# A change to a kernel

A Trainium2 kernel in raw Bass. Each change is traced through the code before it is run; then its result is given, and at the end why.

## The inputs

The reference program's inputs, by name, type and shape:

~~~text
x: float32 [6250, 256]
src: int32 [100000]
dst: int32 [100000]
L0_gnn_W: float32 [256, 256]
L0_gnn_att_src: float32 [8, 32]
L0_gnn_att_dst: float32 [8, 32]
L0_gnn_bias: float32 [256]
L0_mix_wq: float32 [256, 256]
L0_mix_bq: float32 [256]
L0_mix_wk: float32 [256, 256]
L0_mix_bk: float32 [256]
L0_mix_wv: float32 [256, 256]
L0_mix_bv: float32 [256]
L0_mix_wo: float32 [256, 256]
L0_mix_bo: float32 [256]
L0_ffn_Wr: float32 [256, 8]
L0_ffn_br: float32 [8]
L0_ffn_W1: float32 [8, 256, 512]
L0_ffn_b1: float32 [8, 512]
L0_ffn_W2: float32 [8, 512, 256]
L0_ffn_b2: float32 [8, 256]
L0_ffn_gamma: float32 [256]
L0_ffn_beta: float32 [256]
~~~

## The kernel

This version passes the check below. Parts that the changes do not touch are left out, as marked.

~~~python
from contextlib import ExitStack
import concourse.bass as bass
from concourse import mybir
F32 = mybir.dt.float32
I32 = mybir.dt.int32
BF16 = mybir.dt.bfloat16
ALU = mybir.AluOpType
ACT = mybir.ActivationFunctionType
AX_X = mybir.AxisListType.X
P = 128
N, D = 6250, 256
HEADS, FH = 8, 32
EDGES = 100000
EXPERTS, HIDDEN, TOPK = 8, 512, 2
LN_EPS = 1e-5
NORM_EPS = 1e-6
SLOPE = 0.2
# ... lines 18 to 24 stand in the diff
LAST = N - (NT - 1) * P
ROW = D + HEADS
C = D // P
HW = D + 2 * HEADS
QUAD = 4
# ... lines 30 to 42 left out
PAIRS = NT // 2
FJ = HIDDEN // P
EJ = TOPK * FJ
PAD_DST = NP - 1
assert STEPS == BODIES * BODY and NT % 16 == 1 and BODIES >= 2 * PAIRS + 4 and CL % 16 == 0
def gps_layer(nc, x, src, dst, gW, g_as, g_ad, g_bias, wq, bq, wk, bk, wv, bv, wo, bo, Wr, br, W1, b1, W2, b2,
              gamma, beta, out, table, src_pad, dst_pad, asrc_tab, smax_tab, xn_d, xa_d, dst_rows, spread):
    with ExitStack() as ctx:
        def sb(name, shape, dt=F32):
            return ctx.enter_context(nc.sbuf_tensor(name, shape, dt))
        def sem(name):
            return ctx.enter_context(nc.semaphore(name))
        bank = [ctx.enter_context(nc.psum_tensor(f"bank{i}", [P, 512], F32)) for i in range(8)]
        xT = sb("xT", [P, C * NP])
        xTv = xT[:].rearrange("p (c n) -> p c n", c=C)
        acc = sb("acc", [P, NT * ROW])
        accx = acc[:, 0:NT * D].rearrange("p (n f) -> p n f", f=D)
        accv = acc[:].rearrange("p (n f) -> p n f", f=ROW)
        aa = sb("aa", [P, NT * 24])
        aav = aa[:].rearrange("p (n k) -> p n k", k=24)
        mr = sb("mr", [P, NT * 2])
        mrv = mr[:].rearrange("p (n k) -> p n k", k=2)
        ident = sb("ident", [P, P])
        iota_f = sb("iota_f", [P, P])
        ones = sb("ones", [P, P])
        zeros = sb("zeros", [P, D])
        headmask = sb("headmask", [P, P])
        kbmask = sb("kbmask", [P, C, HEADS])
        wg = sb("wg", [P, C, HW])
        wqs, wks, wvs, wos = (sb(n, [P, C, D]) for n in ("wqs", "wks", "wvs", "wos"))
        bks, bvs, bos, gbs, bsum = (sb(n, [1, D]) for n in ("bks", "bvs", "bos", "gbs", "bsum"))
        brs = sb("brs", [1, EXPERTS])
        bqs = sb("bqs", [P, C])
        gam = sb("gam", [P, D])
        bet = sb("bet", [P, D])
        wrs = sb("wrs", [P, C, EXPERTS])
        brow_aa = sb("brow_aa", [1, SW], I32)
        brow_acc = sb("brow_acc", [1, SW], I32)
        dl = sb("dl", [P, SW])
        srci = sb("srci", [P, SW], I32)
        idx = sb("idx", [P, BODY], I32)
        kb = sb("kb", [P, C, HEADS])
        m_sb = sb("m_sb", [P, C, D])
# ... lines 86 to 93 stand in the diff
        at = [0]
        def area(size, parts=P, ints=False):
            a = at[0]
            at[0] += size
            assert at[0] <= WORK, at[0]
            return (worki if ints else work)[0:parts, a:a + size]
        ld_i, ld_f = area(WHOLE, 1, True), area(WHOLE, 1)
        before, stepk, moved = area(WHOLE, NB), area(SW, NB), area(SW, NB)
        kcol, bcol, tcol, tcol_i = area(SC), area(SC), area(SC), area(SC, ints=True)
# ... lines 103 to 105 left out
        rows_i = area(2 * SW, ints=True).rearrange("p (k c e) -> p k c e", k=2, c=SC)
# ... lines 107 to 109 left out
        mv = [area(16).rearrange("p (t k) -> p t k", k=2) for _ in range(2)]
        rstd = [area(8) for _ in range(2)]
        attb = area(2 * D).rearrange("p (k f) -> p k f", k=2)
        xs = [area(D) for _ in range(2)]
        xts = [area(D).rearrange("p (c n) -> p c n", c=C) for _ in range(2)]
# ... lines 115 to 117 left out
        sm = area(NT * HEADS).rearrange("p (n k) -> p n k", k=HEADS)
        at[0] = 0
        gath = area(BODY * ROW).rearrange("p (t f) -> p t f", f=ROW)
        oh = [area(QUAD * P).rearrange("p (t d) -> p t d", t=QUAD) for _ in range(4)]
        oht = [area(QUAD * P).rearrange("p (t e) -> p t e", t=QUAD) for _ in range(2)]
        away = [area(QUAD * P).rearrange("p (t d) -> p t d", t=QUAD) for _ in range(2)]
        dlr = area(BODY * P // 2).bitcast(BF16).rearrange("p (t e) -> p t e", t=BODY)
        et, el = area(QUAD * HEADS).rearrange("p (t k) -> p t k", t=QUAD), area(QUAD * HEADS).rearrange("p (t k) -> p t k", t=QUAD)
        eu = [area(QUAD * HEADS).rearrange("p (t k) -> p t k", t=QUAD) for _ in range(2)]
        ev = area(QUAD * HEADS).rearrange("p (t k) -> p t k", t=QUAD)
# ... lines 128 to 130 left out
        xr, xo = area(2 * D).rearrange("p (t f) -> p t f", f=D), area(2 * D).rearrange("p (t f) -> p t f", f=D)
        rq, rq2, rqx = area(16), area(16), area(2 * D)
        kvg, ksum = area(C * D).rearrange("p (m f) -> p m f", m=C), area(C)
        gT, kvm, ksr = area(C * D), area(C * P).rearrange("p (m f) -> p m f", m=C), area(D, 1)
        at[0] = 0
# ... lines 136 to 144 stand in the diff
        b2s = area(TOPK * D).rearrange("p (e f) -> p e f", e=TOPK)
        b2w = dl[:, 2 * D:3 * D]
        hT = area(EJ * 4 * P).rearrange("p (k n) -> p k n", k=EJ)
        zt, ot = ([area(D) for _ in range(2)] for _ in range(2))
        yb = [dl[:, D * k:D * k + D] for k in range(2)]
        st3, mv3 = area(6), area(2)
        const, ld, pads, padded, wts, w_att = (sem(n) for n in ("const", "ld", "pads", "padded", "weights", "w_att"))
        setup_dve, setup_pe, rows_got, watt = (sem(n) for n in ("setup_dve", "setup_pe", "rows_got", "watt"))
        x_in, x_rest = [sem(f"x_in{i}") for i in range(2)], sem("x_rest")
        rstd_made, rstd2_made, rstd3_made = (sem(n) for n in ("rstd_made", "rstd2_made", "rstd3_made"))
        stat, xs_made, xn_made, xs_turned, xts_out, xts_kept = (sem(n) for n in ("stat", "xs_made", "xn_made", "xs_turned", "xts_out", "xts_kept"))
        h_made, ht_out, aa_kept, xn_stored = (sem(n) for n in ("h_made", "ht_out", "aa_kept", "xn_stored"))
        stored = [sem(f"table_stored{i}") for i in range(2)]
        rows_turned, srci_made, shift_dve, shift_pe, sm_ready, shift_ready = (sem(n) for n in ("rows_turned", "srci_made", "shift_dve", "shift_pe", "sm_ready", "shift_ready"))
        gen_dve, gen_pe, gen_pool, gen_dma, gen_copy, gen_copy2, gen_got, gen_put, gen_scan, gen_done = (
            sem(n) for n in ("gen_dve", "gen_pe", "gen_pool", "gen_dma", "gen_copy", "gen_copy2", "gen_got", "gen_put",
                             "gen_scan", "gen_done"))
        acc_zero, seeded = sem("acc_zero"), sem("seeded")
        idx_staged, oh_made, oht_made, ad_made, eu_made, eu_pos, p_made, weighed, summed, added = (
            sem(n) for n in ("idx_staged", "oh_made", "oht_made", "ad_made", "eu_made", "eu_pos", "p_made",
                             "weighed", "summed", "added"))
        e_dve, away_made, dlr_used, ksum_added, dlb_made, dst_rows_out = (sem(n) for n in ("e_dve", "away_made", "dlr_used", "ksum_added", "dlb_made", "dst_rows_out"))
        dlr_in = [sem(f"dlr_in{j}") for j in range(4)]
        got = [sem(f"gathered{i}") for i in range(BODY)]
        xg_in, kx_out, k_made, k_out, phi_made, g_made = (sem(n) for n in ("xg_in", "kx_out", "k_made", "k_out", "phi_made", "g_made"))
        m_dve, m_pe = sem("m_dve"), sem("m_pe")
# ... lines 171 to 179 stand in the diff
        def field(a, ints=False):
            return (acc[:].bitcast(I32) if ints else acc[:])[0:CH, CL * a:CL * a + CL]
        score = acc[0:CH, 0:CL * HEADS].rearrange("p (j k) -> p j k", k=HEADS)
        f_step, f_dst, i_src, i_dst, i_to = field(8), field(9), field(10, True), field(11, True), field(12, True)
        gx = acc[0:CH, CL * 13:CL * 13 + 16 * HEADS].rearrange("p (j k) -> p j k", k=HEADS)
        gi = acc[:].bitcast(I32)[0:CH, CL * 13 + 128:CL * 13 + 144]
        ends = acc[0:CH, CL * 13 + 144:CL * 13 + 168].rearrange("p (a k) -> p a k", k=HEADS)
# ... lines 187 to 189 left out
        erow = acc[0:HEADS, CL * 13 + 184:CL * 13 + 184 + 3 * CH].rearrange("p (a c) -> p a c", a=3)
        crow = acc[0:HEADS, CL * 13 + 520:CL * 13 + 520 + 3 * CH].rearrange("p (a c) -> p a c", a=3)
        FAR = 65536.0
        def exact_maxima_pool(pool):
# ... lines 194 to 199 left out
            with nc.allow_non_contiguous_dma(reason="one number for each chunk"):
                pool.dma_start(i_next[0:CH - 1, :], dst_flat.rearrange("(p j) -> p j", j=CL)[1:CH, 0:1]).then_inc(gen_dma, 16)
            for t in (asrc_tab, smax_tab):
                pool.dma_start(t.rearrange("(n p) f -> p n f", p=P), aav[:, :, 0:HEADS]).then_inc(gen_dma, 16)
            pool.wait_ge(gen_dma, 80)
            pool.sem_inc(gen_pool, 1)
            with pool.Fori(0, CL // 16) as i:
                pool.tensor_copy(gi, i_src[:, bass.ds(16 * i, 16)]).then_inc(gen_copy, 1)
                pool.wait_ge(gen_copy, 2 * i + 1)
                settle(pool)
                for j in range(16):
                    pool.indirect_dma_start(out=gx[:, j, :], out_offset=None, in_=asrc_tab[:, :],
                                            in_offset=bass.IndirectOffsetOnAxis(ap=gi[:, j:j + 1], axis=0)).then_inc(gen_got, 16)
                pool.wait_ge(gen_got, 256 * i + 256)
                pool.tensor_copy(score[:, bass.ds(16 * i, 16), :], gx).then_inc(gen_copy, 1)
                pool.wait_ge(gen_copy, 2 * i + 2)
                settle(pool)
            pool.sem_inc(gen_pool, 1)
            pool.wait_ge(gen_done, 1)
            with pool.Fori(0, CL // 16) as i:
                pool.tensor_copy(gi, i_to[:, bass.ds(16 * i, 16)]).then_inc(gen_copy2, 1)
                pool.tensor_copy(gx, score[:, bass.ds(16 * i, 16), :]).then_inc(gen_copy2, 1)
                pool.wait_ge(gen_copy2, 2 * i + 2)
                settle(pool)
                for j in range(16):
                    pool.indirect_dma_start(out=smax_tab[:, :], out_offset=bass.IndirectOffsetOnAxis(ap=gi[:, j:j + 1], axis=0),
                                            in_=gx[:, j, :], in_offset=None, bounds_check=NP - 1, oob_is_err=False).then_inc(gen_put, 16)
# ... lines 227 to 230 left out
        def exact_maxima_pe(pe):
            pe.wait_ge(gen_dve, 6)
            for a in range(3):
                last = pe.matmul(bank[0][0:HEADS, a * CH:a * CH + CH], ends[:, a, :], ident[0:CH, 0:CH], start=True, stop=True)
            last.then_inc(gen_pe, 1)
            pe.wait_ge(gen_dve, 12)
            pe.matmul(bank[1][0:CH, 0:HEADS], crow[:, 2, :], ident[0:HEADS, 0:HEADS], start=True, stop=True).then_inc(gen_pe, 1)
        def exact_maxima_dve(dve, linker):
            then = linker(gen_dve)
# ... lines 240 to 244 left out
            then(dve.scalar_tensor_tensor(out=i_to, in0=f_step, scalar=FAR, in1=f_dst, op0=ALU.mult, op1=ALU.add))
# ... lines 246 to 248 left out
            then(dve.tensor_copy(ends[:, 1, :], f_dst[:, CL - 1:CL].broadcast_to([CH, HEADS])))
            dve.tensor_copy(ends[:, 2, :], f_dst[:, 0:1].broadcast_to([CH, HEADS]))
            then(dve.tensor_scalar(f_step, f_step, LOW, None, ALU.mult))
            for k in range(HEADS):
                last = dve.tensor_tensor_scan(score[:, :, k], f_step, score[:, :, k], LOW, ALU.add, ALU.max)
# ... lines 254 to 257 left out
            then(dve.tensor_copy(erow, bank[0][0:HEADS, 0:3 * CH].rearrange("p (a c) -> p a c", a=3)))
# ... lines 259 to 274 left out
        settled = sem("settled")
        def settle(eng):
            eng.sem_inc(settled, 1)
        def blocks_of(engine, starts, width, k, n):
            return nc.values_load_multi_w_load_instructions(
                starts[0:1, bass.ds(k, n)], engines=[engine], min_val=0, max_val=NB * width,
                skip_runtime_bounds_check_because="a block is the sum of NB comparisons, times width")[1]
        def rows_of(t, i, n=1):
            return t[bass.ds(i * P, n * P), :].rearrange("(n p) f -> p n f", p=P)
        @block.sync
        def _(sp):
            with nc.allow_non_contiguous_dma(reason="the last destination of each edge tile"):
# ... lines 287 to 289 left out
            for k, (a, b) in enumerate(((src, src_pad), (dst, dst_pad))):
# ... lines 291 to 299 left out
            with nc.allow_non_contiguous_dma(reason="256 numbers"):
                sp.dma_start(bqs[:], bq.rearrange("(c p) -> p c", p=P)).then_inc(wts, 16)
            for k, (t, w) in enumerate(((gam, gamma), (bet, beta))):
                sp.dma_start(t[:], w.rearrange("(a f) -> a f", a=1).broadcast_to([P, D])).then_inc(out_stored[k], 16)
            for k, w in enumerate((g_as, g_ad)):
                sp.dma_start(attb[:, k, :], w.rearrange("(a h) f -> a (h f)", a=1).broadcast_to([P, D])).then_inc(stored[k], 16)
            sp.dma_start(accx[:, 16:NT - 1, :], rows_of(x, 16, NT - 17)).then_inc(x_rest, 16)
            sp.wait_ge(const, CONSTS)
            sp.dma_start(accx[0:LAST, NT - 1, :], x[(NT - 1) * P:N, :]).then_inc(x_rest, 16)
            def store(u, h):
                g = 2 * u + h
                sp.wait_ge(ht_out, 8 * (g + 1) + 2)
                sp.dma_start(rows_of(table, 8 * g, 8), ht[:, 8 * h:8 * h + 8, 0:ROW]).then_inc(stored[h], 16)
                sp.wait_ge(xn_made, 8 * (g + 1))
                sp.dma_start(rows_of(xn_d, 8 * g, 8), accx[:, bass.ds(8 * g, 8), :]).then_inc(xn_stored, 16)
            with sp.Fori(0, 3) as u:
# ... lines 316 to 318 left out
            sp.dma_start(table[(NT - 1) * P:NP, :], ht[:, 0, 0:ROW]).then_inc(stored[0], 16)
# ... lines 320 to 330 left out
            def att(r, w=2):
# ... lines 332 to 342 left out
                sp.sem_inc(xo_free, 1)
            with sp.Fori(0, PAIRS) as r:
                kv(r)
            kv(PAIRS, 1)
            with sp.Fori(0, PAIRS) as r:
                att(r)
            att(PAIRS, 1)
            def p2(r, q, w=2):
                sp.wait_ge(x1_made, r + 1)
                if w == 2:
                    sp.dma_start(xa[q], rows_of(xa_d, 2 * r, 2)).then_inc(xa_in[q], 16)
                else:
                    sp.dma_start(xa[q][:, 0, :], xa_d[(NT - 1) * P:NP, :]).then_inc(xa_in[q], 16)
            with sp.Fori(0, PAIRS // 2) as u:
# ... lines 357 to 362 stand in the diff
                    sp.dma_start(out[bass.ds((2 * u + q) * P, P), :], ot[q]).then_inc(out_stored[q], 16)
            sp.wait_ge(out_made, NT + 2)
            sp.dma_start(out[(NT - 1) * P:N, :], ot[0][0:LAST, :]).then_inc(out_stored[0], 16)
            sp.wait_ge(out_stored[0], 16 * (PAIRS + 2))
            sp.wait_ge(out_stored[1], 16 * (PAIRS + 1))
        @block.gpsimd
        def _(pool):
            n = [0]
            def link(ins):
                n[0] += 1
                ins.then_inc(const, 1)
                pool.wait_ge(const, n[0])
            pool.memset(pad_i[:, 0, :], 0).then_inc(pads, 1)
            pool.memset(pad_i[:, 1, :], PAD_DST).then_inc(pads, 1)
            link(pool.memset(ones[:], 1.0))
            pool.memset(half[:], -0.5)
            link(pool.memset(zeros[:], 0.0))
            link(pool.memset(ident[:], 0.0))
            link(pool.affine_select(out=ident[:], in_=ident[:], compare_op=ALU.not_equal, fill=1.0, base=0,
                                    pattern=[[-1, P]], channel_multiplier=1))
            link(pool.iota(place[:], [[0, 1]], base=0, channel_multiplier=1, allow_small_or_imprecise_dtypes=True))
            link(pool.iota(bnum, [[0, 1]], base=1, channel_multiplier=1, allow_small_or_imprecise_dtypes=True))
            link(pool.iota(bthr, [[0, 1]], base=P, channel_multiplier=P, allow_small_or_imprecise_dtypes=True))
            link(pool.iota(stepk, [[1, SW]], base=0, channel_multiplier=0, allow_small_or_imprecise_dtypes=True))
            link(pool.iota(kcol, [[P, SC]], base=0, channel_multiplier=1, allow_small_or_imprecise_dtypes=True))
            link(pool.iota(iota_f[:], [[1, P]], base=0, channel_multiplier=0, allow_small_or_imprecise_dtypes=True))
            link(pool.memset(headmask[:], 0.0))
            for k in range(P // FH):
                last = pool.memset(headmask[FH * k:FH * k + FH, FH * k:FH * k + FH], 1.0)
            link(last)
            link(pool.memset(kbmask[:], 0.0))
# ... lines 394 to 404 stand in the diff
            def deviation(g, h, width=8):
                pool.wait_ge(stat, 3 * g + 3)
                pool.tensor_tensor(rstd[h][:, 0:width], mv[h][:, 0:width, 1], half[:, 0:width], ALU.pow).then_inc(rstd_made, 1)
            for k, t in enumerate((dst_pad, src_pad)):
                deviation(k, k)
# ... lines 410 to 412 left out
                for c in range(SC):
                    pool.indirect_dma_start(out=rows_i[:, 1 - k, c, :], out_offset=None, in_=t[:, :],
                                            in_offset=bass.IndirectOffsetOnAxis(ap=tcol_i[:, c:c + 1], axis=0)).then_inc(rows_got, 16)
            pool.wait_ge(wts, 16 * WEIGHTS)
            pool.tensor_add(bsum[:], bos[:], gbs[:]).then_inc(const, 1)
            def keep(i, j):
                pool.wait_ge(ht_out, i + 1 + 2)
                pool.tensor_copy(aav[:, bass.ds(i, 1), 0:16], ht[:, j:j + 1, D:HW]).then_inc(aa_kept, 1)
            pool.sem_inc(aa_kept, 16)
            with pool.Fori(0, 2) as u:
# ... lines 423 to 433 left out
            general = pool.value_load(flag[0:1, 0:1], min_val=0, max_val=1)
            with pool.If(general):
                exact_maxima_pool(pool)
            pool.sem_inc(sm_ready, 1)
            pool.wait_ge(stored[0], 16 * 5)
            pool.wait_ge(stored[1], 16 * 4)
            def gathers(i):
                for j in range(BODY):
                    if j % QUAD == 0:
                        pool.wait_ge(idx_staged, 4 * i + j // QUAD + 1)
                        pool.wait_ge(summed, BODY * i + j + QUAD)
                        settle(pool)
                    pool.indirect_dma_start(out=gath[:, j, :], out_offset=None, in_=table[:, :],
# ... lines 447 to 470 stand in the diff
                pool.wait_ge(yb_made, i + 1)
                pool.tensor_add(yb[q], yb[q], b2w).then_inc(yb_full, 1)
                pool.wait_ge(z_dve, 3 * i + 3)
                pool.tensor_tensor(mv3[:, 1:2], mv3[:, 1:2], half[:, 0:1], ALU.pow).then_inc(rstd3_made, 1)
# ... lines 475 to 480 left out
                pool.tensor_add(ot[q], zt[q], accv[:, bass.ds(i, 1), 0:D].rearrange("p a f -> p (a f)")).then_inc(out_made, 1)
            pool.wait_ge(w2_scaled, 1)
            pool.sem_inc(out_made, 2)
            with pool.Fori(0, PAIRS) as u:
# ... lines 485 to 488 left out
        def _(act):
            act.sem_inc(xts_out, 2)
            act.sem_inc(xts_kept, 2)
            act.sem_inc(ht_out, 2)
# ... lines 493 to 496 left out
            def keep_turned(i, q):
                act.copy(xTv[:, :, bass.ds(i * P, P)], bank[q][:, 0:D].rearrange("p (c n) -> p c n", c=C)).then_inc(xts_kept, 1)
# ... lines 499 to 504 left out
            with act.Fori(0, 3) as u:
# ... lines 506 to 518 left out
            def load_dlr(q, j):
                act.wait_ge(dlr_used, q + 1)
                act.dma_start(dlr[:, QUAD * (j % 4):QUAD * (j % 4) + QUAD, :],
                              dst_rows[bass.ds(QUAD * q, QUAD), :].rearrange("(a t) e -> a t e", a=1).broadcast_to([P, QUAD, P])).then_inc(dlr_in[j % 4], 16)
            def one_hot_far(q):
                act.wait_ge(oh_made, q + 1)
                for t in range(QUAD):
                    last = act.activation(away[1][:, t, :], iota_f[:], ACT.Abs, bias=dl[:, bass.ds(QUAD * q + t, 1)], scale=-1.0)
                last.then_inc(away_made, 1)
            def one_hots(q, j, u):
                act.wait_ge(dlr_in[j % 4], 16 * u + 16)
                act.wait_ge(oht_made, q + 1)
                act.activation(away[0], dlr[:, QUAD * (j % 4):QUAD * (j % 4) + QUAD, :], ACT.Abs, bias=place[:], scale=-1.0).then_inc(dlr_used, 1)
                act.wait_ge(away_made, q + 1)
                act.wait_ge(summed, QUAD * q + QUAD)
                act.activation(oh[j % 4], away[1], ACT.Relu, bias=ones[:, 0:1], scale=-1.0).then_inc(oh_made, 1)
                act.wait_ge(dlr_used, q + 1 + 4)
                act.wait_ge(ad_made, q + 1)
                act.activation(oht[j % 2], away[0], ACT.Relu, bias=ones[:, 0:1], scale=-1.0).then_inc(oht_made, 1)
            def p_of(q, j):
# ... lines 539 to 541 left out
                act.activation(gath[:, 4 * (j % 4):4 * (j % 4) + 4, D:ROW], ev, ACT.Exp, scale=-1.0).then_inc(p_made, 1)
            def stage(q, j):
                o = QUAD * (j % 4)
                act.copy(idx[:, o:o + QUAD], srci[:, bass.ds(QUAD * q + BODY, QUAD)]).then_inc(idx_staged, 1)
            def kv_h0(r, w=2):
                n = w * P
                act.wait_ge(k_made, r + 1)
                act.copy(kxs[:, :, 0:n], xTv[:, :, bass.ds(2 * P * r, n)]).then_inc(kx_out, 1)
# ... lines 550 to 554 left out
            def att_h0(r, w=2):
# ... lines 556 to 558 left out
                for m in range(C):
                    sl = slice(m * 2 * P, m * 2 * P + n)
                    act.activation(ea[:, sl], bank[5][:, sl], ACT.Exp, bias=bqs[:, m:m + 1])
                    last = act.activation(eb[:, sl], bank[5][:, sl], ACT.Relu, bias=bqs[:, m:m + 1])
                last.then_inc(q_out, 1)
            def att_h1(r, w=2):
                act.wait_ge(rq_made, r + 1)
                act.wait_ge(rq_spread, r + 1)
                act.copy(rqx[:, 0:w * D].rearrange("p (k f) -> p k f", f=FH),
                         rq[:, 0:w * HEADS].unsqueeze(2).broadcast_to([P, w * HEADS, FH])).then_inc(rqx_made, 1)
# ... lines 569 to 584 left out
            act.sem_inc(dlr_used, 4)
            act.sem_inc(oht_made, 1)
            act.sem_inc(oh_made, 1)
            act.sem_inc(k_out, 1)
            act.sem_inc(q_out, 1)
# ... lines 590 to 600 left out
            with act.Fori(1, PAIRS) as i:
# ... lines 602 to 605 left out
            with act.Fori(0, PAIRS) as r:
                body(A + r, {0: lambda: att_h0(r)}, {1: lambda: att_h1(r)})
            body(A + PAIRS, {0: lambda: att_h0(PAIRS, 1)}, {1: lambda: att_h1(PAIRS, 1)}, left=1)
            body(BODIES - 1, {}, {}, left=0)
            def y_evac(r, q, w=2):
# ... lines 611 to 625 stand in the diff
                    act.activation(hT[:, k, 0:w * P], bank[k % 4][:, 0:w * P], ACT.Gelu, bias=b1s[:, k:k + 1]).then_inc(hid_out, 1)
            act.sem_inc(hid_out, 4)
            with act.Fori(0, NT // 4) as g:
                hidden(g)
            hidden(NT // 4, 1)
        @block.tensor
        def _(pe):
            pe.wait_ge(const, CONSTS)
# ... lines 634 to 644 left out
            pe.sem_inc(xs_turned, 2)
            pe.sem_inc(h_made, 2)
# ... lines 647 to 660 left out
            with pe.Fori(0, 3) as u:
# ... lines 662 to 680 left out
            general = pe.value_load(flag[0:1, 0:1], min_val=0, max_val=1)
# ... lines 682 to 684 left out
            pe.sem_inc(summed, BODY)
            pe.sem_inc(ad_made, 2)
            pe.matmul(bank[6][:], zeros[:, 0:P], zeros[:].unsqueeze(1).broadcast_to([P, C, D]), start=True, stop=False)
            for t in (k_made, g_made, rq_spread, att_made):
                pe.sem_inc(t, 1)
            def spread_ad(q, j, b):
                pe.wait_ge(oht_made, q + 1 + 1)
                if not (isinstance(q, int) and q < 2):
                    pe.wait_ge(eu_made, q - 1)
                for t in range(QUAD):
                    o = AD_AT + 16 * t
                    last = pe.matmul(bank[2 if j % 2 == 0 else 7][:, o:o + 16], oht[j % 2][:, t, :], aa[:, 8:][:, bass.ds(b[t], 16)], start=True, stop=True)
                last.then_inc(ad_made, 1)
            def sum_up(q, j):
                pe.wait_ge(oh_made, q + 1 + 1)
                pe.wait_ge(weighed, q + 1)
                for t in range(QUAD):
                    pe.wait_ge(added, QUAD * q + t + 1)
                    pe.matmul(bank[SUMS[t]][:, 0:ROW], oh[j % 4][:, t, :], gath[:, 4 * (j % 4) + t, :], start=True, stop=True).then_inc(summed, 1)
# ... lines 704 to 747 left out
            def att_h0(r, w=2):
                n = w * P
                pe.wait_ge(q_out, r + 1)
                if not (isinstance(r, int) and r == 0):
                    pe.wait_ge(xo_made, r)
                for m in range(C):
                    for c in range(C):
                        last = pe.matmul(bank[5][:, m * 2 * P:m * 2 * P + n], wqs[:, c, m * P:m * P + P], xTv[:, c, bass.ds(2 * P * r, n)],
# ... lines 756 to 798 left out
            with pe.Fori(1, PAIRS) as i:
# ... lines 800 to 806 left out
            with pe.Fori(1, PAIRS - 1) as r:
                body(A + r, att(r))
            body(A + PAIRS - 1, att(PAIRS - 1, 2, 1))
            body(A + PAIRS, {**att(PAIRS, 1), 3: lambda: None})
            body(BODIES - 1, {1: lambda: att_h3(PAIRS, PAIRS + 1, 1)}, last=True)
            pe.wait_ge(added, STEPS + 4)
# ... lines 813 to 819 stand in the diff
                        last = pe.transpose(bank[q][:, c * D + t * P:c * D + t * P + P], ys[q][:, t, c * P:c * P + P], ident[:])
                last.then_inc(y_turned, 1)
                k = P if w == 2 else LAST
                for t in range(w):
                    last = pe.matmul(bank[2][0:1, 0:D], ones[0:k, 0:1], ys[q][0:k, t, :], start=False, stop=(w == 1))
                last.then_inc(y_used, 1)
            with pe.Fori(0, PAIRS // 2) as u:
# ... lines 827 to 829 left out
            pe.wait_ge(route_dve, 1)
            for c in range(C):
                last = pe.matmul(bank[3][:, c:c + 1], mrow[0:1, c * P:c * P + P], ones[0:1, 0:1], start=True, stop=True)
            last.then_inc(route_pe, 1)
            pe.wait_ge(route_dve, 2)
# ... lines 835 to 844 stand in the diff
                for k in range(EJ):
                    e, j = k // FJ, k % FJ
                    pe.wait_ge(hid_out, EJ * g + k + 1)
                    for c in range(C):
# ... lines 849 to 854 stand in the diff
                        if t == 0:
                            pe.wait_ge(hid_out, EJ * g + k + 5)
                        last = pe.matmul(bank[4 + t % 2][:, 0:D], hT[:, k, t * P:t * P + P], w2s[:, k, :], start=(k == 0), stop=(k == EJ - 1))
                    last.then_inc(moe_made, 1)
            with pe.Fori(0, NT // 4) as g:
# ... lines 860 to 862 left out
        def _(dve):
            def linker(s, n=0):
                count = [n]
                def then(ins):
                    count[0] = count[0] + 1
                    ins.then_inc(s, 1)
                    dve.wait_ge(s, count[0])
                return then
            def tile_of(i):
                return accx[:, bass.ds(i, 1), :].rearrange("p a f -> p (a f)")
            def statistics(g, h, width=8):
                then = linker(stat, 3 * g)
                settle(dve)
                for j in range(width):
                    last = dve.bn_stats(stats[:, j, :], tile_of(8 * g + j))
# ... lines 878 to 882 left out
                dve.tensor_scalar(mv[h][:, 0:width, 1], mv[h][:, 0:width, 1], LN_EPS, None, ALU.add).then_inc(stat, 1)
            def normalize(g, h, width=8):
                dve.wait_ge(rstd_made, g + 1)
                for j in range(width):
                    xj = tile_of(8 * g + j)
                    mean, rs = mv[h][:, j, 0:1], rstd[h][:, j:j + 1]
                    dve.wait_ge(xs_turned, 8 * g + j + 1)
                    dve.tensor_scalar(xs[j % 2], xj, mean, rs, ALU.subtract, ALU.mult).then_inc(xs_made, 1)
                    dve.tensor_scalar(xj, xj, mean, rs, ALU.subtract, ALU.mult).then_inc(xn_made, 1)
            then = linker(setup_dve)
# ... lines 893 to 897 left out
            dve.wait_ge(const, CONSTS)
# ... lines 899 to 903 left out
            then(dve.tensor_reduce(cnt, before, AX_X, ALU.add))
# ... lines 905 to 907 left out
            for k in range(2):
                for t, width in ((brow_aa, 24), (brow_acc, ROW)):
                    dve.tensor_scalar(t[0:1, k * SW // 2:(k + 1) * SW // 2], bank[2 + k][0:1, 0:SW // 2], float(width), None, ALU.mult)
            then(dve.tensor_copy(bcol, bank[4][:, 0:SC]))
            dve.tensor_scalar(b128, bcol, float(P), None, ALU.mult)
            then(dve.scalar_tensor_tensor(out=tcol, in0=bcol, scalar=-1.0, in1=kcol, op0=ALU.mult, op1=ALU.add))
            then(dve.tensor_scalar(tcol_i, tcol, float(ET - 1), None, ALU.min))
            dve.wait_ge(wts, 16 * WEIGHTS)
            for k in range(2):
                dve.wait_ge(stored[k], 16)
                last = dve.tensor_mul(prod[:, k, :, :], wg[:, :, 0:D], attb[:, k:k + 1, :].broadcast_to([P, C, D]))
            last.then_inc(watt, 1)
            dve.wait_ge(watt, 1)
            for k in range(2):
                for c in range(C):
                    last = dve.tensor_reduce(wg[:, c, D + HEADS * k:D + HEADS * k + HEADS], prod[:, k, c, :].rearrange("p (h f) -> p h f", f=FH), AX_X, ALU.add)
            last.then_inc(watt, 1)
            dve.wait_ge(x_rest, 32)
            with dve.Fori(0, 2) as u:
                for h in range(2):
                    normalize(2 * u + h, h)
                    statistics(2 * u + 2 + h, h)
            normalize(4, 0)
            statistics(6, 0, 1)
            normalize(5, 1)
            normalize(6, 0, 1)
# ... lines 934 to 966 left out
            dve.scalar_tensor_tensor(out=aav[:, :, 16:24], in0=sm, scalar=SLOPE, in1=sm, op0=ALU.mult, op1=ALU.max).then_inc(shift_ready, 1)
# ... lines 968 to 970 left out
            dve.sem_inc(added, 4)
            dve.sem_inc(ksum_added, 2)
            for t in (phi_made, phiq_made, qn_made, xo_made, xo_free):
                dve.sem_inc(t, 1)
            def weigh(q, j):
# ... lines 976 to 978 left out
                dve.tensor_mul(h, h, g[:, :, D:ROW].unsqueeze(3).broadcast_to([P, QUAD, HEADS, FH])).then_inc(weighed, 1)
            def score_and_add(score_q, js, u, add_q, b):
                def add(t):
                    if add_q is not None:
# ... lines 983 to 986 left out
                        dve.tensor_add(sums, sums, bank[SUMS[t]][:, 0:ROW]).then_inc(added, 1)
# ... lines 988 to 995 left out
                dve.tensor_add(et, gath[:, 4 * (js % 4):4 * (js % 4) + 4, D:ROW], ad[:, :, 0:8]).then_inc(e_dve, 1)
                add(0)
                dve.wait_ge(e_dve, 2 * score_q + 1)
                dve.scalar_tensor_tensor(out=el, in0=et, scalar=SLOPE, in1=et, op0=ALU.mult, op1=ALU.max).then_inc(e_dve, 1)
# ... lines 1000 to 1002 left out
                add(2)
                add(3)
            def halves(t, n):
                return t[:, 0:2 * D].rearrange("p (m n) -> p m n", m=2)[:, :, 0:n]
            def kv_h1(r, w=2):
                dve.wait_ge(k_out, r + 2)
                dve.wait_ge(g_made, r + 1)
                dve.scalar_tensor_tensor(out=ph[:, 0:w * D], in0=ea[:, 0:w * D], scalar=1.0, in1=eb[:, 0:w * D],
                                         op0=ALU.min, op1=ALU.add).then_inc(phi_made, 1)
# ... lines 1012 to 1015 left out
            def m_stage():
                then = linker(m_dve)
# ... lines 1018 to 1020 left out
                for m in range(C):
                    dve.tensor_scalar(kb[:, m, :], kbmask[:, m, :], ksum[:, m:m + 1], None, ALU.mult)
# ... lines 1023 to 1026 left out
                then(dve.tensor_mul(kvm, bank[5][:, 0:D].rearrange("p (m f) -> p m f", m=C), headmask[:].unsqueeze(1).broadcast_to([P, C, P])))
                dve.wait_ge(m_pe, 3)
                then(dve.tensor_copy(m_sb[:], bank[6][:].rearrange("p (m f) -> p m f", m=C)))
            def att_h1(r, w=2):
# ... lines 1031 to 1033 left out
                dve.scalar_tensor_tensor(out=halves(ph, n), in0=halves(ea, n), scalar=1.0, in1=halves(eb, n),
                                         op0=ALU.min, op1=ALU.add).then_inc(phiq_made, 1)
            def att_h2(r, w=2):
                dve.wait_ge(norm_made, r + 1)
                then = linker(norm_dve, r)
                then(dve.tensor_scalar(rq2[:, 0:8 * w], bank[5][:, 0:8 * w], NORM_EPS, None, ALU.add))
# ... lines 1040 to 1050 left out
            def body(i, hooks, last=False):
                b = blocks_of(mybir.EngineType.DVE, brow_acc, ROW, BODY * i, BODY)
# ... lines 1053 to 1064 left out
            with dve.Fori(1, PAIRS) as i:
# ... lines 1066 to 1075 left out
            with dve.Fori(1, PAIRS) as r:
                body(A + r, att(r))
            body(A + PAIRS, att(PAIRS, 1))
            body(BODIES - 1, {2: lambda: att_h4(PAIRS, 1)}, last=True)
            dve.wait_ge(added, STEPS + 4)
            then = linker(den_done)
# ... lines 1082 to 1123 stand in the diff
                dve.wait_ge(route_act, k)
                then(dve.tensor_reduce(rt[:, a:a + 1], ex, AX_X, ALU.add))
                then(dve.reciprocal(rt[:, a + 1:a + 2], rt[:, a:a + 1]))
                then(dve.tensor_scalar(out_, ex, rt[:, a + 1:a + 2], None, ALU.mult))
            def first_greatest(v, top, where, then):
                then(dve.tensor_reduce(top, v, AX_X, ALU.max))
                then(dve.tensor_scalar(rt[:, 72:80], v, top, 100.0, ALU.is_lt, ALU.mult))
                then(dve.tensor_add(rt[:, 80:88], rt[:, 72:80], iota_f[0:1, 0:8]))
                then(dve.tensor_reduce(where, rt[:, 80:88], AX_X, ALU.min))
            then = linker(route_dve)
            dve.wait_ge(y_used, PAIRS + 1 + 2)
            then(dve.tensor_scalar(mrow, bank[2][0:1, 0:D], 1.0 / N, None, ALU.mult))
            dve.wait_ge(route_pe, 1)
            then(dve.tensor_copy(mcol, bank[3][:, 0:C]))
            dve.wait_ge(route_pe, 2)
            then(dve.tensor_add(rt[:, 0:8], bank[3][0:1, 16:24], brs[:]))
            softmax(rt[:, 0:8], rt[:, 16:24], 1, rt[:, 26:34], 24, then)
            then(dve.tensor_scalar(rt[:, 64:72], rt[:, 26:34], float(N), 1e-30, ALU.mult, ALU.max))
            then(dve.reciprocal(rt[:, 72:80], rt[:, 64:72]))
            then(dve.tensor_scalar(rt[:, 80:88], rt[:, 72:80], CAPACITY, 1.0, ALU.mult, ALU.min))
            then(dve.tensor_mul(rt[:, 96:104], rt[:, 26:34], rt[:, 80:88]))
            softmax(rt[:, 96:104], rt[:, 40:48], 2, rt[:, 56:64], 48, then)
            first_greatest(rt[:, 56:64], rt[:, 88:89], sel[:, 2:3], then)
# ... lines 1147 to 1152 stand in the diff
            then(dve.reciprocal(sel[:, 0:1], rt[:, 91:92]))
# ... lines 1154 to 1164 stand in the diff
            then(dve.tensor_scalar(b2w, b2s[:, 0, :], selb[:, 0:1], None, ALU.mult))
            dve.scalar_tensor_tensor(out=b2w, in0=b2s[:, 1, :], scalar=selb[:, 1:2], in1=b2w, op0=ALU.mult, op1=ALU.add).then_inc(w2_scaled, 1)
            dve.sem_inc(z_made, 2)
            def finish(i, q):
                x1 = accv[:, bass.ds(i, 1), 0:D].rearrange("p a f -> p (a f)")
                dve.tensor_scalar(yb[q], x1, mr[:, bass.ds(2 * i, 1)], mr[:, bass.ds(2 * i + 1, 1)], ALU.subtract, ALU.mult).then_inc(yb_made, 1)
# ... lines 1171 to 1175 left out
                then = linker(z_dve, 3 * i)
                settle(dve)
                then(dve.bn_stats(st3, zt[q]))
                settle(dve)
                then(dve.bn_aggr(mv3, st3))
                dve.tensor_scalar(mv3[:, 1:2], mv3[:, 1:2], LN_EPS, None, ALU.add).then_inc(z_dve, 1)
                dve.wait_ge(rstd3_made, i + 1)
                dve.tensor_scalar(zt[q], zt[q], mv3[:, 0:1], mv3[:, 1:2], ALU.subtract, ALU.mult).then_inc(zn_made, 1)
            with dve.Fori(0, PAIRS) as u:
# ... lines 1185 to 1190 left out
_SCRATCH = [("table", (NP, ROW), F32), ("src_pad", (ET, P), I32), ("dst_pad", (ET, P), I32), ("asrc_tab", (NP, HEADS), F32),
            ("smax_tab", (NP, HEADS), F32), ("xn_d", (NP, D), F32), ("xa_d", (NP, D), F32), ("dst_rows", (SW, P), BF16)]
# ... lines 1193 to 1209 left out
~~~

## The check

Each version is built for the chip and then run in the instruction-level simulator with its race detector on. The run must end, and the outputs must be finite and agree with the reference within bounds. A version can fail by a data race, a semaphore race, a deadlock, NaN or inf, wrong values, a read of memory that it has not written, or a refusal by the build. The simulator fills memory that was never written with NaN and refuses most reads of bytes that still belong to an earlier tile.

## Change 1, to the kernel above

~~~diff
--- before.py
+++ after.py
@@ -18,7 +18,7 @@
 CAPACITY = float(-(-N * 5 // (4 * EXPERTS)))
 SPREAD = 60.0
 LOW = -1.0e38
-CONSTS, WEIGHTS, ROUTE = 16, 12, 33
+CONSTS, WEIGHTS, ROUTE = 15, 12, 32
 EXPS = (5, 14, 28)
 NT = -(-N // P)
 NP = NT * P
@@ -86,8 +86,6 @@
         half = sb("half", [P, 8])
         place = sb("place", [P, 1])
         flag = sb("flag", [1, 1], I32)
-        mult7 = sb("mult7", [P, 7])
-        pidx7 = sb("pidx7", [P, 7])
         WORK = 17072
         work = sb("work", [P, WORK])
         worki = work[:].bitcast(I32)
@@ -136,9 +134,10 @@
         ys = [area(2 * D).rearrange("p (t f) -> p t f", f=D) for _ in range(2)]
         xa = [area(2 * D).rearrange("p (t f) -> p t f", f=D) for _ in range(2)]
         st2 = area(12).rearrange("p (t k) -> p t k", k=6)
+        ab2 = [area(4).rearrange("p (t k) -> p t k", k=2) for _ in range(2)]
         mv2 = [area(4).rearrange("p (t k) -> p t k", k=2) for _ in range(2)]
         mrow, mcol, rt, sel, selb = area(D, 1), area(C), area(128, 1), area(4, 1), area(4)
-        eidx = area(7 * TOPK, ints=True).rearrange("p (e k) -> p e k", k=7)
+        sel_i = area(TOPK, 1, ints=True)
         w1s = area(TOPK * C * HIDDEN).rearrange("p (e c f) -> p e c f", e=TOPK, c=C)
         w2s = area(EJ * D).rearrange("p (k f) -> p k f", f=D)
         b1s = area(EJ)
@@ -171,9 +170,10 @@
         xr_in, q_made, q_out, phiq_made, norm_made, norm_dve, rq_made, rqx_made, rq_spread, qn_made, att_made, xo_made, xo_stored, xo_free = (
             sem(n) for n in ("xr_in", "q_made", "q_out", "phiq_made", "norm_made", "norm_dve", "rq_made", "rqx_made",
                              "rq_spread", "qn_made", "att_made", "xo_made", "xo_stored", "xo_free"))
-        den_done, x1_dve, x1_made, y_made, y_turned, y_out, y_used = (sem(n) for n in ("den_done", "x1_dve", "x1_made", "y_made", "y_turned", "y_out", "y_used"))
+        den_done, x1_dve, x1_scaled, ab_made, x1_made, y_made, y_turned, y_out, y_used = (sem(n) for n in ("den_done", "x1_dve", "x1_scaled", "ab_made", "x1_made", "y_made", "y_turned", "y_out", "y_used"))
         xa_in = [sem(f"xa_in{i}") for i in range(2)]
-        route_dve, route_pe, route_act, w_picked, w2_scaled = (sem(n) for n in ("route_dve", "route_pe", "route_act", "w_picked", "w2_scaled"))
+        route_dve, route_pe, route_act, picked, w1_in, w2_in, w2_scaled = (
+            sem(n) for n in ("route_dve", "route_pe", "route_act", "picked", "w1_in", "w2_in", "w2_scaled"))
         hid_made, hid_out, moe_made, yb_made, yb_full, z_made, z_dve, zn_made, zg_made, out_made = (
             sem(n) for n in ("hid_made", "hid_out", "moe_made", "yb_made", "yb_full", "z_made", "z_dve", "zn_made", "zg_made", "out_made"))
         out_stored = [sem(f"out_stored{i}") for i in range(2)]
@@ -357,6 +357,15 @@
                 for q in range(2):
                     p2(2 * u + q, q)
             p2(PAIRS, 0, 1)
+            sp.wait_ge(picked, 1)
+            sp.wait_ge(y_out, PAIRS + 3)
+            for e in range(TOPK):
+                pick = bass.ds(sp.value_load(sel_i[0:1, e:e + 1], min_val=0, max_val=EXPERTS - 1), 1)
+                sp.dma_start(w1s[:, e, :, :], W1[pick, :, :].rearrange("a (c p) f -> p (a c) f", p=P)).then_inc(w1_in, 16)
+                with nc.allow_non_contiguous_dma(reason="512 numbers"):
+                    sp.dma_start(b1s[:, e * FJ:(e + 1) * FJ], b1[pick, :].rearrange("a (j p) -> p (a j)", p=P)).then_inc(w1_in, 16)
+                sp.dma_start(w2s[:, e * FJ:(e + 1) * FJ, :], W2[pick, :, :].rearrange("a (j p) f -> p (a j) f", p=P)).then_inc(w2_in, 16)
+                sp.dma_start(b2s[:, e, :], b2[pick, :].broadcast_to([P, D])).then_inc(w2_in, 16)
             with sp.Fori(0, PAIRS) as u:
                 for q in range(2):
                     sp.wait_ge(out_made, 2 * u + q + 1 + 2)
@@ -394,11 +403,6 @@
             for c in range(C):
                 for k in range(P // FH):
                     last = pool.memset(kbmask[FH * k:FH * k + FH, c, 4 * c + k:4 * c + k + 1], 1.0)
-            link(last)
-            for k, rows in enumerate((D, D, HIDDEN, HIDDEN, HIDDEN, HIDDEN, 1)):
-                off = (0, P, 0, P, 2 * P, 3 * P, 0)[k]
-                last = pool.memset(mult7[:, k:k + 1], float(rows))
-                pool.iota(pidx7[:, k:k + 1], [[0, 1]], base=off, channel_multiplier=1 if k < 6 else 0, allow_small_or_imprecise_dtypes=True)
             link(last)
             link(pool.memset(accx[:, NT - 1, :], 0.0))
             assert n[0] == CONSTS, n[0]
@@ -447,24 +451,25 @@
                                             in_offset=bass.IndirectOffsetOnAxis(ap=idx[:, j:j + 1], axis=0)).then_inc(got[j], 16)
             with pool.Fori(0, BODIES) as i:
                 gathers(i)
+            pool.sem_inc(x1_made, 2)
+            def add_xa(r, q, u, w=2):
+                t1 = accv[:, bass.ds(2 * r, w), 0:D]
+                pool.wait_ge(x1_scaled, r + 1)
+                pool.wait_ge(xa_in[q], 16 * u + 16)
+                pool.tensor_add(t1, t1, xa[q][:, 0:w, :]).then_inc(x1_made, 1)
             def deviation2(r, q, w=2):
-                pool.wait_ge(x1_dve, 4 * r + 4)
+                pool.wait_ge(x1_dve, 3 * r + 3)
                 pool.tensor_tensor(mv2[q][:, 0:w, 1], mv2[q][:, 0:w, 1], half[:, 0:w], ALU.pow).then_inc(rstd2_made, 1)
-            with pool.Fori(0, PAIRS // 2) as u:
+            add_xa(0, 0, 0)
+            add_xa(1, 1, 0)
+            deviation2(0, 0)
+            with pool.Fori(0, PAIRS // 2 - 1) as u:
                 for q in range(2):
-                    deviation2(2 * u + q, q)
+                    add_xa(2 * u + q + 2, q, u + 1)
+                    deviation2(2 * u + q + 1, 1 - q)
+            add_xa(PAIRS, 0, PAIRS // 2, 1)
+            deviation2(PAIRS - 1, 1)
             deviation2(PAIRS, 0, 1)
-            pool.wait_ge(route_dve, ROUTE)
-            for e in range(TOPK):
-                def pick(out_, tab, k):
-                    pool.indirect_dma_start(out=out_, out_offset=None, in_=tab,
-                                            in_offset=bass.IndirectOffsetOnAxis(ap=eidx[:, e, k:k + 1], axis=0)).then_inc(w_picked, 16)
-                for c in range(C):
-                    pick(w1s[:, e, c, :], W1.rearrange("e d f -> (e d) f"), c)
-                for j in range(FJ):
-                    pick(w2s[:, e * FJ + j, :], W2.rearrange("e f d -> (e f) d"), 2 + j)
-                    pick(b1s[:, e * FJ + j:e * FJ + j + 1], b1.rearrange("e (f a) -> (e f) a", a=1), 2 + j)
-                pick(b2s[:, e, :], b2[:, :], 6)
             pool.wait_ge(out_stored[0], 16)
             pool.wait_ge(out_stored[1], 16)
             def tail(i, q, u):
@@ -611,15 +616,29 @@
                 act.wait_ge(y_turned, r + 1)
                 act.copy(xTv[:, :, bass.ds(2 * P * r, w * P)],
                          bank[q][:].rearrange("p (c n) -> p c n", c=C)[:, :, 0:w * P]).then_inc(y_out, 1)
+            def normalize(r, q, w=2):
+                act.wait_ge(ab_made, 3 * r + 3)
+                act.wait_ge(y_used, r + 1)
+                for t in range(w):
+                    x1 = accv[:, bass.ds(2 * r + t, 1), 0:D].rearrange("p a f -> p (a f)")
+                    last = act.activation(ys[q][:, t, :], x1, ACT.Identity, bias=ab2[q][:, t, 1:2], scale=ab2[q][:, t, 0:1])
+                last.then_inc(y_made, 1)
             act.sem_inc(y_out, 2)
-            with act.Fori(0, PAIRS // 2) as u:
+            act.sem_inc(y_made, 2)
+            normalize(0, 0)
+            with act.Fori(0, PAIRS // 2 - 1) as u:
                 for q in range(2):
+                    normalize(2 * u + q + 1, 1 - q)
                     y_evac(2 * u + q, q)
+            normalize(PAIRS - 1, 1)
+            y_evac(PAIRS - 2, 0)
+            normalize(PAIRS, 0, 1)
+            y_evac(PAIRS - 1, 1)
             y_evac(PAIRS, 0, 1)
             for k, sl in enumerate((slice(16, 24), slice(40, 48), slice(90, 91))):
                 act.wait_ge(route_dve, EXPS[k])
                 act.activation(rt[:, sl], rt[:, sl], ACT.Exp).then_inc(route_act, 1)
-            act.wait_ge(w_picked, 16 * TOPK * (C + 2 * FJ + 1))
+            act.wait_ge(w1_in, 16 * 2 * TOPK)
             def hidden(g, w=4):
                 for k in range(EJ):
                     act.wait_ge(hid_made, EJ * g + k + 1)
@@ -813,7 +832,7 @@
             pe.matmul(bank[2][0:1, 0:D], zeros[:, 0:1], zeros[:, 0:D], start=True, stop=False)
             pe.sem_inc(y_used, 2)
             def turn_y(r, q, w=2):
-                pe.wait_ge(y_made, r + 1)
+                pe.wait_ge(y_made, r + 1 + 2)
                 pe.wait_ge(y_out, r + 1)
                 for c in range(C):
                     for t in range(w):
@@ -835,10 +854,9 @@
             for c in range(C):
                 last = pe.matmul(bank[3][0:1, 16:16 + EXPERTS], mcol[:, c:c + 1], wrs[:, c, :], start=(c == 0), stop=(c == C - 1))
             last.then_inc(route_pe, 1)
-            pe.wait_ge(route_dve, ROUTE - 2)
+            pe.wait_ge(route_dve, ROUTE - 1)
             pe.matmul(bank[3][:, 32:36], ones[0:1, :], sel, start=True, stop=True).then_inc(route_pe, 1)
-            pe.wait_ge(w_picked, 16 * TOPK * (C + 2 * FJ + 1))
-            pe.wait_ge(w2_scaled, 1)
+            pe.wait_ge(w1_in, 16 * 2 * TOPK)
             pe.wait_ge(y_out, PAIRS + 3)
             def experts(g, w=4):
                 n = w * P
@@ -849,6 +867,7 @@
                         last = pe.matmul(bank[k % 4][:, 0:n], w1s[:, e, c, j * P:j * P + P], xTv[:, c, bass.ds(4 * P * g, n)],
                                          start=(c == 0), stop=(c == C - 1))
                     last.then_inc(hid_made, 1)
+                pe.wait_ge(w2_scaled, 1)
                 for t in range(w):
                     pe.wait_ge(z_made, 4 * g + t + 1)
                     for k in range(EJ):
@@ -1082,42 +1101,45 @@
             den = accv[:, :, D:ROW]
             then(dve.tensor_scalar(den, den, 1e-30, None, ALU.max))
             then(dve.reciprocal(den, den))
-            dve.sem_inc(x1_made, 2)
-            def x1_of(r, q, u, w=2):
-                then = linker(x1_dve, 4 * r)
+            def scale(r, w=2):
                 t1 = accv[:, bass.ds(2 * r, w), :]
                 h = t1[:, :, 0:D].rearrange("p t (k f) -> p t k f", f=FH)
-                then(dve.tensor_mul(h, h, t1[:, :, D:ROW].unsqueeze(3).broadcast_to([P, w, HEADS, FH])))
-                dve.wait_ge(xa_in[q], 16 * u + 16)
-                dve.tensor_add(t1[:, :, 0:D], t1[:, :, 0:D], xa[q][:, 0:w, :]).then_inc(x1_made, 1)
+                dve.tensor_mul(h, h, t1[:, :, D:ROW].unsqueeze(3).broadcast_to([P, w, HEADS, FH])).then_inc(x1_scaled, 1)
+            def statistics2(r, q, w=2):
+                then = linker(x1_dve, 3 * r)
                 dve.wait_ge(x1_made, r + 1 + 2)
                 settle(dve)
                 for t in range(w):
-                    last = dve.bn_stats(st2[:, t, :], t1[:, t, 0:D])
+                    last = dve.bn_stats(st2[:, t, :], accv[:, bass.ds(2 * r + t, 1), 0:D].rearrange("p a f -> p (a f)"))
                 then(last)
+                if not (isinstance(r, int) and r < 2):
+                    dve.wait_ge(ab_made, 3 * r - 3)
                 settle(dve)
                 for t in range(w):
                     last = dve.bn_aggr(mv2[q][:, t, :], st2[:, t, :])
                 then(last)
                 dve.tensor_scalar(mv2[q][:, 0:w, 1], mv2[q][:, 0:w, 1], LN_EPS, None, ALU.add).then_inc(x1_dve, 1)
-            def y_of(r, q, w=2):
-                t1 = accv[:, bass.ds(2 * r, w), :]
+            def factors(r, q, w=2):
                 dve.wait_ge(rstd2_made, r + 1)
-                dve.tensor_copy(mrv[:, bass.ds(2 * r, w), :], mv2[q][:, 0:w, :])
-                dve.wait_ge(y_used, r + 1)
-                for t in range(w):
-                    last = dve.tensor_scalar(ys[q][:, t, :], t1[:, t, 0:D], mv2[q][:, t, 0:1], mv2[q][:, t, 1:2], ALU.subtract, ALU.mult)
-                last.then_inc(y_made, 1)
-            def round_(u, w=2):
-                x1_of(2 * u + 1, 1, u)
-                y_of(2 * u, 0)
-                x1_of(2 * u + 2, 0, u + 1, w)
-                y_of(2 * u + 1, 1)
-            x1_of(0, 0, 0)
+                dve.wait_ge(y_made, r + 1)
+                dve.tensor_copy(mrv[:, bass.ds(2 * r, w), :], mv2[q][:, 0:w, :]).then_inc(ab_made, 1)
+                dve.tensor_copy(ab2[q][:, 0:w, 0], mv2[q][:, 0:w, 1]).then_inc(ab_made, 1)
+                dve.scalar_tensor_tensor(out=ab2[q][:, 0:w, 1], in0=mv2[q][:, 0:w, 0], scalar=-1.0, in1=mv2[q][:, 0:w, 1],
+                                         op0=ALU.mult, op1=ALU.mult).then_inc(ab_made, 1)
+            scale(0)
+            scale(1)
+            statistics2(0, 0)
             with dve.Fori(0, PAIRS // 2 - 1) as u:
-                round_(u)
-            round_(PAIRS // 2 - 1, 1)
-            y_of(PAIRS, 0, 1)
+                for q in range(2):
+                    scale(2 * u + q + 2)
+                    statistics2(2 * u + q + 1, 1 - q)
+                    factors(2 * u + q, q)
+            scale(PAIRS, 1)
+            statistics2(PAIRS - 1, 1)
+            factors(PAIRS - 2, 0)
+            statistics2(PAIRS, 0, 1)
+            factors(PAIRS - 1, 1)
+            factors(PAIRS, 0, 1)
             def softmax(src_, ex, k, out_, a, then):
                 then(dve.tensor_reduce(rt[:, a:a + 1], src_, AX_X, ALU.max))
                 then(dve.tensor_scalar(ex, src_, rt[:, a:a + 1], None, ALU.subtract))
@@ -1147,6 +1169,7 @@
             then(dve.tensor_scalar(rt[:, 104:112], iota_f[0:1, 0:8], sel[:, 2:3], -4.0, ALU.is_equal, ALU.mult))
             then(dve.tensor_add(rt[:, 112:120], rt[:, 56:64], rt[:, 104:112]))
             first_greatest(rt[:, 112:120], rt[:, 89:90], sel[:, 3:4], then)
+            dve.tensor_copy(sel_i, sel[:, 2:4]).then_inc(picked, 1)
             then(dve.tensor_sub(rt[:, 90:91], rt[:, 89:90], rt[:, 88:89]))
             dve.wait_ge(route_act, 3)
             then(dve.tensor_scalar(rt[:, 91:92], rt[:, 90:91], 1.0, None, ALU.add))
@@ -1154,11 +1177,7 @@
             then(dve.tensor_mul(sel[:, 1:2], rt[:, 90:91], sel[:, 0:1]))
             dve.wait_ge(route_pe, 3)
             then(dve.tensor_copy(selb, bank[3][:, 32:36]))
-            for e in range(TOPK):
-                last = dve.scalar_tensor_tensor(out=eidx[:, e, :], in0=mult7[:], scalar=selb[:, 2 + e:3 + e], in1=pidx7[:], op0=ALU.mult, op1=ALU.add)
-            then(last)
-            dve.wait_ge(route_dve, ROUTE)
-            dve.wait_ge(w_picked, 16 * TOPK * (C + 2 * FJ + 1))
+            dve.wait_ge(w2_in, 16 * 2 * TOPK)
             for e in range(TOPK):
                 w2e = w2s[:, e * FJ:(e + 1) * FJ, :]
                 dve.tensor_scalar(w2e, w2e, selb[:, e:e + 1], None, ALU.mult)
~~~

### Trace

1. Hunks in order.
 - Constants: CONSTS 16→15, ROUTE 33→32.
 - Buffers: mult7 and pidx7 go, and eidx goes. ab2 (two of 4) and sel_i (2 ints) come into the last `work` overlay.
 - Semaphores: x1_scaled, ab_made, picked, w1_in and w2_in come in; w_picked goes.
 - SP: loads w1s, b1s, w2s and b2s by a register index.
 - Pool: one linked pair is removed. add_xa takes over the xa addition, deviation2 counts by 3, and the indirect picks go.
 - ACT: normalize writes ys. It waits on w1_in before the hidden layer.
 - PE: y_made is offset by 2, the route wait is ROUTE - 1, w1_in replaces w_picked, and w2_scaled moves into `experts` below the hidden matmuls.
 - DVE: x1_of and y_of become scale, statistics2 and factors. sel_i is copied, the eidx step goes, and w2_in is awaited.

2. Does CONSTS = 15 fit? The linked Pool operations are ones, zeros, ident, affine_select, place, bnum, bthr, stepk, kcol and iota_f (10), two for headmask, two for kbmask and one for accx. That is 15, and the assert agrees.

3. Does ROUTE fit? On DVE: mrow 1, mcol 2, logits 3, softmax max 4 and sub 5 (EXPS 5), then 6, 7, 8. Capacity takes 9 to 12 and the second softmax 13 and 14 (EXPS 14), then 15 to 17. first_greatest takes 18 to 21, then 22 and 23, then 24 to 27. The sub is 28 (EXPS 28), add 29, reciprocal 30, sel[:, 1:2] 31, selb 32. PE waits for 31 before it reads `sel`, so all four columns are written. The counts are right.

4. Overlay space: 8 + 2 come in and 14 go, so the total shrinks by 4 elements. ys is 0..1024, xa 1024..2048, and w1s starts at 2472. All of these lie over edge-phase buffers.

5. Can SP load xa too early? `pool.sem_inc(x1_made, 2)` now follows the issue of the last gathers instead of DVE's `dve.wait_ge(added, STEPS + 4)`. xa covers gath slots 3 to 7, quads 0 and 1 of the last body. SP reaches p2 only after att(PAIRS, 1), whose output comes from DVE's att_h4 at hook 2 of body BODIES-1. The bodies of SP's att and DVE's body are left out. DVE loads block numbers for BODY * i onward in each body, which suggests that quads 0 and 1 are added by then. The printed lines do not settle this, so it stays a secondary doubt.

6. xa reuse: p2(2) waits x1_made ≥ 3, which is 2 plus add_xa(0). add_xa(2, 0, 1) waits xa_in[0] ≥ 32, the second load. A middle trip, r = 12: p2 needs 13, so adds 0 to 10 are done. Last: add_xa(24, 0, 12) waits 208 = 13 loads. These agree.

7. DVE and Pool trips. DVE issues scale 0, scale 1, stat 0, then for k: scale(k+2), stat(k+1), factors(k). Pool issues add 0, add 1, dev 0, then add(k+2), dev(k+1). factors(0) needs dev(0), which precedes add(2). stat(2) waits ab_made ≥ 3, given by factors(0), before mv2[0] is overwritten. The loop ends at k = 21. Then stat(23) waits 66 from factors(21) and stat(24) waits 69 from factors(22). x1_dve counts 3 per r against `3 * r + 3`. There is no cycle.

8. ACT and PE trips. normalize(k) waits ab_made 3k+3 and y_used k+1, which is turn k-2 done. turn_y(k) waits y_made k+3, normalize k. factors(k) waits y_made k+1, normalize k-2, which frees ab2[q]. ACT runs normalize(k+1) before y_evac(k). Turn(k-1), which normalize(k+1) needs, only wants evac k-3. The tail goes normalize 23, evac 22, normalize 24, evac 23, evac 24. This finishes. The value x·rs + (−mean·rs) equals the old form, and bias and scale are [P,1] operands, which ScalarE takes.

9. The SP loads. sel_i is written from sel[:, 2:4] after first_greatest's own waits, and SP waits for picked. The shapes [P, C, 512], [P, 4], [P, 4, 256] and [P, 256] match their targets. w1_in receives 4 × 16 = 64 and so does w2_in; the waits are 16 * 2 * TOPK = 64. The DMA page's rule, to wait for the full count, is met. w2s and b2s are complete before DVE scales them, and PE waits w2_scaled before it reads w2s.

10. What else did the old `pe.wait_ge(w2_scaled, 1)` ahead of `experts` order? PE writes `bank[3][:, 32:36]` from `sel` and raises route_pe to 3. DVE waits for 3 and runs `then(dve.tensor_copy(selb, bank[3][:, 32:36]))`, route_dve 32. w2_scaled comes after that copy, so the old wait kept PE off bank[3] until DVE had read it. Now PE waits only w1_in ≥ 64 and y_out ≥ PAIRS + 3, then enters `experts`.

11. Is the copy ordered before the new write by another path? For g = 0, k = 3, PE waits hid_out ≥ 4, then `bank[k % 4][:, 0:n]` with n = 512 writes all of bank[3], columns 32 to 35 included. hid_out's first 4 come from `act.sem_inc(hid_out, 4)`, which follows ACT's w1_in wait; ACT's last route_dve wait is 28. w1_in follows `picked`, raised after count 27. y_out is older still. z_made and w2_scaled are awaited only after the k loop. PE's last route_dve wait is 31, and the copy is 32. No chain reaches from the copy to the matmul.

12. The PSUM page says that a TensorE write and a VectorE read in one bank and quadrant must be kept apart by semaphore; the overlap here is also of the same bytes. The weight DMAs may usually be slow enough to hide it, but that is timing and not an order. Banks 0 to 2 have their routing reads ordered earlier: bank[2] is read for mrow at count 1.

13. Weighing: the counts, waits and shapes close, and no deadlock shows. The bank[3] pair, DVE's selb read against PE's first-group k = 3 hidden matmul, is unordered on every schedule. The early x1_made release is only a possible race of the same class. The race detector is expected to report bank[3].

Verdict before the run: it fails with a data race (chance of passing: 6 in 100).

### Result

The version failed with a data race.

~~~text
PsumBankConflict: PSUM bank conflict (core 0): PE WRITE(bank3) and the earlier DVE READ(bank3) both use PSUM bank 3, partitions 0-31, and nothing orders them: the earlier instruction is DVE instruction #2354 and engine PE is only synchronized with DVE instructions through #2353.
Prior Instruction I-7907 : DVE TensorCopy wait:S[route_pe]>=3 out=[dt.float32@work_set+2466:[[17072, 128], [1, 4]]] in=[dt.float32@bank3_set+32:[[512, 128], [1, 4]]]  update:S[route_dve]++1
Current Instruction I-4971 :  PE Matmult wait:S[hid_out]>=R[PE_tmp_4968] out=[dt.float32@bank3_set:[[512, 128], [1, 512]]] in=[dt.float32@xT_set:R[PE_tmp_4948][[12544, 128], [1, 512]], dt.float32@work_set+2856:[[17072, 128], [1, 128]]] start_tensor_calc=True stop_tensor_calc=False tile_size=(128, 128) tile_position=(0, 0) 
~~~

## Trying a fix

Steps 10 and 11 found this. DVE #2354, the `selb` copy from `bank3_set+32`, is route_dve count 32. PE, known to be past DVE only through #2353, writes all 512 columns of bank 3 in the k = 3 hidden matmul. The repair here orders that copy before `experts`.

~~~diff
--- before.py
+++ after.py
@@ -857,4 +857,5 @@
             pe.wait_ge(route_dve, ROUTE - 1)
             pe.matmul(bank[3][:, 32:36], ones[0:1, :], sel, start=True, stop=True).then_inc(route_pe, 1)
+            pe.wait_ge(route_dve, ROUTE)
             pe.wait_ge(w1_in, 16 * 2 * TOPK)
             pe.wait_ge(y_out, PAIRS + 3)
~~~

The `selb` copy raises route_dve to ROUTE = 32, so the new wait orders it before every hidden matmul, while `w2_scaled` stays below them. The copy needs only route_pe 3, which PE raises before this wait, so no cycle forms; count 33 follows 32 on DVE. The early x1_made release remains a doubt, but the run went past it without a report. Faults in the tail, including left-out lines, could still show. Chance of passing: 88 in 100.

The patched version passed the check.

The run confirms that the added wait cures the fault: the check passes, though the patched version was not run on a chip. The wait also holds the first group's k = 0 to 2, though k = 3 is the first hidden matmul that writes bank 3; the later `w2_scaled` wait is kept. The pass does not prove the early x1_made release safe.

## Why change 1 failed

The PSUM page of the Trainium skill gives the deciding rule: a TensorE write and a VectorE read of one bank and quadrant need a semaphore between them.

Before the change two paths gave that order. `pe.wait_ge(w2_scaled, 1)` stood ahead of `experts`, and Pool issued the w_picked loads after `pool.wait_ge(route_dve, ROUTE)`. The change removed the second and moved the first below the hidden matmuls.

By that page an overlap on the chip raises PSUM_COLLISION and mostly corrupts the read, here `selb`, whose first two columns scale `w2s` and `b2s`. The time that the weight DMAs take may hide the overlap, but it orders nothing; this was not run on a chip.

The trace in hindsight. The forecast of a data race was right. Steps 10 and 11 decided it, and they hold: they asked what else the moved w2_scaled wait had ordered, and named the copy and the k = 3 matmul before the run. Recounted: CONSTS 15, ROUTE 32, w1_in 64, `208 = 13 loads`, 66 from factors(21), 69 from factors(22), w1s at 2472; all hold.

Step 5 rested on left-out bodies and stayed a doubt about the early x1_made release. The patched version keeps that release and passes, so the check has no objection to it.

To carry over. When a wait is moved later or a load is re-sourced from an earlier signal, list every earlier access that the old wait ordered, not only the data it names. For each PSUM bank that TensorE writes next, check that a semaphore chain leads to that write from every earlier ScalarE or VectorE access, read or write, of the same bank and 32-partition quadrant.
